# A change to a kernel

A Trainium2 kernel in raw Bass. Each change is traced through the code before it is run; then its result is given, and at the end why.

## The kernel

This version passes the check below.

~~~python
from contextlib import ExitStack
import concourse.bass as bass
from concourse import mybir
F32 = mybir.dt.float32
F32R = mybir.dt.float32r
I32 = mybir.dt.int32
ALU = mybir.AluOpType
ACT = mybir.ActivationFunctionType
P = 128
DMA = 16
LOOKED_UP = 7
TILES_PER_TURN = 4
ROW_SLOTS = 2
GROUP = 4
QUADS = 4
ONEHOT_SLOTS = 4
def features_by_way(table_rows):
    by_size = sorted(range(len(table_rows)), key=lambda f: (table_rows[f], f))
    looked_up = sorted(by_size[:LOOKED_UP])
    return [f for f in range(len(table_rows)) if f not in looked_up], looked_up
def pair_blocks(features, chunk_rows):
    shapes = []
    def cover(first, n):
        if n <= 4:
            shapes.append((first, n - 1, first + 1, n - 1))
            return
        a = n // 2
        for j in range(0, n - a, chunk_rows // a):
            shapes.append((first, a, first + a + j, min(chunk_rows // a, n - a - j)))
        cover(first, a)
        cover(first + a, n - a)
    cover(0, features)
    shapes.sort(key=lambda b: -b[1] * b[3])
    used, blocks = [], []
    for i, n, j, m in shapes:
        fits = [c for c in range(len(used)) if used[c] + n * m <= chunk_rows]
        if not fits:
            fits = [len(used)]
            used.append(0)
        blocks.append((i, n, j, m, fits[0], used[fits[0]]))
        used[fits[0]] += n * m
    return blocks, used
def dlrm_tower(nc, x_t, ids, ids_looked, gathered, looked, w1, b1, w2, b2, w3, y_out):
    B = ids.shape[0]
    D = x_t.shape[0]
    NGATHER, NLOOK = len(gathered), len(looked)
    F = NGATHER + NLOOK
    NF = F + 1
    H1, H2 = w1.shape[1], w2.shape[1]
    N1, N2 = H1 // P, H2 // P
    TILES = B // P
    TURNS = TILES // TILES_PER_TURN
    TURN = TILES_PER_TURN * P
    HALF = 2 * P
    GROUPS = [list(range(f, min(f + GROUP, NGATHER))) for f in range(0, NGATHER, GROUP)]
    NG = len(GROUPS)
    BANK_SAMPLES = P // 2
    ROUNDS = BANK_SAMPLES // QUADS
    TABLE_P = 125
    CHUNKS = looked[0][1].shape[0] // TABLE_P
    ONEHOTS = NLOOK * CHUNKS
    assert D == P and TILES_PER_TURN == 4 and TILES % TILES_PER_TURN == 0 and NG == 5 and N1 == 4 and NLOOK == 7
    assert ROUNDS * F * 4 <= 2048 and CHUNKS == 8 and ONEHOT_SLOTS == 4
    assert all(table.shape[0] == TABLE_P * CHUNKS for _, table in looked)
    z_moves, k_rows = pair_blocks(NF, P)
    KZ = len(k_rows)
    MOVED = DMA * len(z_moves)
    with ExitStack() as ctx:
        def sb(name, shape, dt=F32):
            return ctx.enter_context(nc.sbuf_tensor(name, shape, dt))
        def psum(name, shape):
            return ctx.enter_context(nc.psum_tensor(name, shape, F32))
        def sem(name):
            return ctx.enter_context(nc.semaphore(name))
        identity = sb("identity", [P, P])
        x_sb = sb("x_sb", [P, 2, HALF])
        idx_all = sb("idx_all", [P, TILES, F], I32)
        idx = sb("idx", [P, TILES_PER_TURN, F], I32)
        rows = sb("rows", [P, ROW_SLOTS, NGATHER, D])
        emb = sb("emb", [P, TILES_PER_TURN, P, NF])
        dots = sb("dots", [P, F * HALF])
        h1 = sb("h1", [P, N1 * HALF])
        dots_ijs = [dots[first:first + F, :].rearrange("i (j s) -> i j s", s=HALF) for first in (0, 32)]
        h1_nb = h1[:, :].rearrange("p (n b) -> p n b", b=HALF)
        z = sb("z", [P, 2, KZ, HALF])
        w1_sb = sb("w1_sb", [P, KZ + 1, H1])
        w2_sb = sb("w2_sb", [P, N1, H2])
        w3_sb = sb("w3_sb", [P, N2])
        b1_sb = sb("b1_sb", [P, N1])
        b2_sb = sb("b2_sb", [P, N2])
        h2 = sb("h2", [P, N2, HALF])
        y_sb = sb("y_sb", [1, HALF])
        table_hi = sb("table_hi", [TABLE_P, NLOOK, CHUNKS * D], F32R)
        table_lo = sb("table_lo", [TABLE_P, NLOOK, CHUNKS * D], F32R)
        ids_sb = sb("ids_sb", [P, NLOOK, TURN], I32)
        row_of = sb("row_of", [P, CHUNKS])
        onehot = sb("onehot", [TABLE_P, ONEHOT_SLOTS, TURN], F32R)
        fit = F * HALF // (CHUNKS * D)
        raw = [(dots, k) if k < fit else (h1, k - fit) for k in range(NLOOK)]
        raw = [where[0:TABLE_P, k * CHUNKS * D:(k + 1) * CHUNKS * D] for where, k in raw]
        turned = [psum(f"turned{i}", [P, 512]) for i in range(2)]
        dot_ps = [psum(f"dot_ps{i}", [P, 512]) for i in range(2)]
        looked_ps = psum("looked_ps", [P, TURN])
        h1_ps = psum("h1_ps", [P, N1, HALF])
        h2_ps = psum("h2_ps", [P, N2, HALF])
        h2_flat = h2_ps[:, :, :].rearrange("p n b -> p (n b)")
        y_ps = h1_ps[0:1, 0, :]
        weights_in = sem("weights_in")
        x_in = [sem("x_in_even"), sem("x_in_odd")]
        identity_zero = sem("identity_zero")
        identity_ready = sem("identity_ready")
        row_of_ready = sem("row_of_ready")
        idx_in = sem("idx_in")
        idx_ready = sem("idx_ready")
        rows_in = [[sem(f"rows_in{v}_{g}") for g in range(NG)] for v in range(ROW_SLOTS)]
        table_in = [sem(f"table_in{k}") for k in range(NLOOK)]
        hi_ready = sem("hi_ready")
        lo_ready = sem("lo_ready")
        ids_in = sem("ids_in")
        onehot_ready = sem("onehot_ready")
        onehot_used = sem("onehot_used")
        looked_taken = sem("looked_taken")
        pool_steps = sem("pool_steps")
        sp_steps = sem("sp_steps")
        turned_full = sem("turned_full")
        emb_act = sem("emb_act")
        emb_dve = sem("emb_dve")
        emb_x = sem("emb_x")
        dots_full = [sem(f"dots_full{k}") for k in range(2)]
        dots_act = sem("dots_act")
        dots_dve = sem("dots_dve")
        z_in = [sem("z_in_even"), sem("z_in_odd")]
        h1_full = sem("h1_full")
        h1_ready = sem("h1_ready")
        h2_full = sem("h2_full")
        h2_ready = sem("h2_ready")
        y_full = sem("y_full")
        y_ready = sem("y_ready")
        y_stored = [sem("y_stored_even"), sem("y_stored_odd")]
        def count(value):
            return not isinstance(value, int) or value > 0
        def tiles_before(turn, u):
            return turn * TILES_PER_TURN + u
        def halves_before(turn, u):
            return turn * (TILES_PER_TURN // 2) + u // 2
        def groups_before(turn, u, g):
            return turn * (TILES_PER_TURN * NG) + (u * NG + g)
        def even_groups_before(turn, u, g):
            return turn * (TILES_PER_TURN * NG // 2) + (u * NG + g + 1) // 2
        def odd_groups_before(turn, u, g):
            return turn * (TILES_PER_TURN * NG // 2) + (u * NG + g) // 2
        def is_even(u, g):
            return (u * NG + g) % 2 == 0
        in_h2_bank = (2, 5)
        bank_before = {0: 6 - NLOOK, 1: 0, 2: 5 - NLOOK, 3: 1, 4: 3, 5: 2, 6: 4}
        def in_turns(eng):
            yield 0
            with eng.Fori(1, TURNS) as turn:
                yield turn
        block = ctx.enter_context(nc.Block())
        @block.sync
        def _(sp):
            def load_ids(turn):
                if count(turn):
                    sp.wait_ge(onehot_ready, turn * ONEHOTS)
                    sp.sem_inc(sp_steps, 1)
                sp.dma_start(ids_sb[:, :, :], ids_looked[:, bass.ds(turn * TURN, TURN)].partition_broadcast(P)) \
                    .then_inc(ids_in, DMA)
            def load_x(half, parity, wait=True):
                if wait:
                    sp.wait_ge(h1_full, (half - 1) * N1)
                    sp.sem_inc(sp_steps, 1)
                sp.dma_start(x_sb[:, parity, :], x_t[:, bass.ds(half * HALF, HALF)]).then_inc(x_in[parity], DMA)
            def move_pairs(turn, parity):
                half = turn * 2 + parity
                sp.wait_ge(dots_act, half * 2 + 2)
                sp.wait_ge(dots_dve, half * 2 + 2)
                sp.sem_inc(sp_steps, 1)
                if count(half - 1):
                    sp.wait_ge(h1_full, (half - 1) * N1)
                for i, n, j, m, chunk, row in z_moves:
                    sp.dma_start(z[row:row + n * m, parity, chunk, :], dots_ijs[parity][i:i + n, j - 1:j - 1 + m, :]) \
                        .then_inc(z_in[parity], DMA)
            def store_y(half, parity):
                sp.wait_ge(y_ready, half + 1)
                sp.sem_inc(sp_steps, 1)
                sp.dma_start(y_out[:, bass.ds(half * HALF, HALF)], y_sb[:, :]).then_inc(y_stored[parity], DMA)
            sp.dma_start(idx_all[:, :, :], ids.rearrange("(t p) f -> p t f", p=P)).then_inc(idx_in, DMA)
            load_ids(0)
            load_x(0, 0, wait=False)
            sp.wait_ge(hi_ready, NLOOK)
            load_x(1, 1, wait=False)
            for c, k in enumerate(k_rows):
                sp.dma_start(w1_sb[0:k, c, :], w1[c * P:c * P + k, :]).then_inc(weights_in, DMA)
            sp.dma_start(w1_sb[:, KZ, :], w1[KZ * P:KZ * P + D, :]).then_inc(weights_in, DMA)
            sp.dma_start(w2_sb[:, :, :], w2.rearrange("(c p) n -> p c n", p=P)).then_inc(weights_in, DMA)
            sp.dma_start(w3_sb[:, :], w3).then_inc(weights_in, DMA)
            sp.dma_start(b1_sb[:, :], b1).then_inc(weights_in, DMA)
            sp.dma_start(b2_sb[:, :], b2).then_inc(weights_in, DMA)
            move_pairs(0, 0)
            with sp.Fori(1, TURNS) as turn:
                load_ids(turn)
                move_pairs(turn - 1, 1)
                load_x(turn * 2, 0)
                store_y(turn * 2 - 2, 0)
                load_x(turn * 2 + 1, 1)
                store_y(turn * 2 - 1, 1)
                move_pairs(turn, 0)
            move_pairs(TURNS - 1, 1)
            store_y(TURNS * 2 - 2, 0)
            store_y(TURNS * 2 - 1, 1)
            sp.wait_ge(y_stored[0], DMA * TURNS)
            sp.wait_ge(y_stored[1], DMA * TURNS)
        WEIGHTS = DMA * (KZ + 1 + 4)
        @block.gpsimd
        def _(pool):
            pool.memset(identity[:, :], 0.0).then_inc(identity_zero, 1)
            pool.wait_ge(identity_zero, 1)
            pool.affine_select(out=identity[:, :], in_=identity[:, :], compare_op=ALU.not_equal, fill=1.0,
                               base=0, pattern=[[-1, P]], channel_multiplier=1).then_inc(identity_ready, 1)
            pool.iota(row_of[:, :], pattern=[[1, CHUNKS]], base=0, channel_multiplier=CHUNKS,
                      allow_small_or_imprecise_dtypes=True).then_inc(row_of_ready, 1)
            def gather(turn, u):
                v = u % ROW_SLOTS
                pool.tensor_copy(idx[:, u, :], idx_all[:, tiles_before(turn, u), :]).then_inc(idx_ready, 1)
                pool.wait_ge(idx_ready, tiles_before(turn, u) + 1)
                pool.sem_inc(pool_steps, 1)
                for g, group in enumerate(GROUPS):
                    before = groups_before(turn, u - ROW_SLOTS, g) + 1
                    if count(before):
                        pool.wait_ge(turned_full, before)
                        pool.sem_inc(pool_steps, 1)
                    for n in group:
                        feature, table = gathered[n]
                        pool.indirect_dma_start(
                            out=rows[:, v, n, :], out_offset=None, in_=table,
                            in_offset=bass.IndirectOffsetOnAxis(ap=idx[:, u, feature:feature + 1], axis=0),
                        ).then_inc(rows_in[v][g], DMA)
            pool.wait_ge(idx_in, DMA)
            for u in range(TILES_PER_TURN):
                gather(0, u)
            with pool.Fori(1, TURNS) as turn:
                for u in range(TILES_PER_TURN):
                    gather(turn, u)
        @block.tensor
        def _(pe):
            def look_up(turn, k, chunks=range(CHUNKS)):
                bank = h2_flat if k in in_h2_bank else looked_ps[:, :]
                if chunks[0] == 0:
                    before = turn * NLOOK + (bank_before[k] + 1)
                    if count(before):
                        pe.wait_ge(looked_taken, before)
                    if not count(turn):
                        pe.wait_ge(hi_ready, k + 1)
                        pe.wait_ge(lo_ready, k + 1)
                for c in chunks:
                    slot = onehot[:, c % ONEHOT_SLOTS, :]
                    pe.wait_ge(onehot_ready, turn * ONEHOTS + (k * CHUNKS + c + 1))
                    pe.matmul(bank, table_hi[:, k, c * D:(c + 1) * D], slot, start=c == 0, stop=False)
                    pe.matmul(bank, table_lo[:, k, c * D:(c + 1) * D], slot,
                              start=False, stop=c == CHUNKS - 1).then_inc(onehot_used, 1)
            def transpose_group(turn, u, g):
                group, v = GROUPS[g], u % ROW_SLOTS
                pe.wait_ge(rows_in[v][g], halves_before(turn, u) * (DMA * len(group)) + DMA * len(group))
                if is_even(u, g):
                    bank, taken, before = turned[0], emb_act, even_groups_before(turn, u, g)
                else:
                    bank, taken, before = turned[1], emb_dve, odd_groups_before(turn, u, g)
                if count(before):
                    pe.wait_ge(taken, before)
                for n, f in enumerate(group):
                    last = pe.transpose(bank[:, n * P:(n + 1) * P], rows[:, v, f, :], identity[:, :])
                last.then_inc(turned_full, 1)
            def dot_quarter(turn, u, q):
                k = q // 2
                if q == 0:
                    pe.wait_ge(looked_taken, turn * NLOOK + NLOOK)
                    pe.wait_ge(emb_act, even_groups_before(turn, u, NG))
                    pe.wait_ge(emb_dve, odd_groups_before(turn, u, NG))
                    pe.wait_ge(emb_x, tiles_before(turn, u) + 1)
                if q % 2 == 0 and count(tiles_before(turn, u)):
                    pe.wait_ge((dots_act, dots_dve)[k], tiles_before(turn, u))
                for n in range(ROUNDS // 2 * QUADS):
                    r, a = ROUNDS // 2 * (q % 2) + n // QUADS, n % QUADS
                    s = k * BANK_SAMPLES + r * QUADS + a
                    last = pe.matmul(dot_ps[k][32 * a:32 * a + F, r * F:(r + 1) * F],
                                     emb[:, u, s, 0:F], emb[:, u, s, 1:NF], start=True, stop=True)
                if q % 2 == 1:
                    last.then_inc(dots_full[k], 1)
            def dot_tile(turn, u):
                for q in range(4):
                    dot_quarter(turn, u, q)
            def transpose_and_dot(turn, u, dots_u):
                for g in range(3):
                    transpose_group(turn, u, g)
                    dot_quarter(turn, dots_u, g)
                transpose_group(turn, u, 3)
                transpose_group(turn, u, 4)
                dot_quarter(turn, dots_u, 3)
            def transpose_and_look_up(turn, u, k):
                for g in range(NG):
                    transpose_group(turn, u, g)
                    if g < 4:
                        look_up(turn, k, range(2 * g, 2 * g + 2))
            def layer1(turn, parity):
                pe.wait_ge(z_in[parity], turn * MOVED + MOVED)
                if parity == 1:
                    pe.wait_ge(y_ready, turn * 2 + 1)
                for n in range(N1):
                    for c, k in enumerate(k_rows):
                        pe.matmul(h1_ps[:, n, :], w1_sb[0:k, c, n * P:(n + 1) * P], z[0:k, parity, c, :],
                                  start=c == 0, stop=False)
                    pe.matmul(h1_ps[:, n, :], w1_sb[:, KZ, n * P:(n + 1) * P], x_sb[:, parity, :],
                              start=False, stop=True).then_inc(h1_full, 1)
            def layer2(half):
                for n in range(N2):
                    for c in range(N1):
                        if n == 0:
                            pe.wait_ge(h1_ready, half * N1 + c + 1)
                        last = pe.matmul(h2_ps[:, n, :], w2_sb[:, c, n * P:(n + 1) * P], h1_nb[:, c, :],
                                         start=c == 0, stop=c == N1 - 1)
                    last.then_inc(h2_full, 1)
            def layer3(half):
                for c in range(N2):
                    pe.wait_ge(h2_ready, half * N2 + c + 1)
                    last = pe.matmul(y_ps, w3_sb[:, c:c + 1], h2[:, c, :], start=c == 0, stop=c == N2 - 1)
                last.then_inc(y_full, 1)
            pe.wait_ge(identity_ready, 1)
            for turn in in_turns(pe):
                if count(turn):
                    layer1(turn - 1, 0)
                look_up(turn, 0)
                if count(turn):
                    layer2(turn * 2 - 2)
                transpose_and_look_up(turn, 0, 1)
                if count(turn):
                    layer3(turn * 2 - 2)
                look_up(turn, 2)
                if count(turn):
                    layer1(turn - 1, 1)
                look_up(turn, 3)
                if count(turn):
                    layer2(turn * 2 - 1)
                transpose_and_look_up(turn, 1, 4)
                if count(turn):
                    layer3(turn * 2 - 1)
                look_up(turn, 5)
                transpose_and_look_up(turn, 2, 6)
                dot_tile(turn, 0)
                dot_tile(turn, 1)
                transpose_and_dot(turn, 3, 2)
                dot_tile(turn, 3)
                if not count(turn):
                    pe.wait_ge(weights_in, WEIGHTS)
            layer1(TURNS - 1, 0)
            layer2(TURNS * 2 - 2)
            layer3(TURNS * 2 - 2)
            layer1(TURNS - 1, 1)
            layer2(TURNS * 2 - 1)
            layer3(TURNS * 2 - 1)
        def copy_group(eng, copy, turn, u, g, done):
            eng.wait_ge(turned_full, groups_before(turn, u, g) + 1)
            if g < 2:
                if count(turn):
                    eng.wait_ge(dots_full[1], tiles_before(turn - 1, u) + 1)
            group = GROUPS[g]
            source = turned[0 if is_even(u, g) else 1][:, 0:len(group) * P].rearrange("d (f s) -> d f s", s=P)
            target = emb[:, u, :, group[0]:group[-1] + 1].rearrange("d s f -> d f s")
            copy(target, source).then_inc(done, 1)
        def copy_dots(eng, copy, turn, u, k, done):
            eng.wait_ge(dots_full[k], tiles_before(turn, u) + 1)
            if u % 2 == 0 and count(turn):
                eng.wait_ge(z_in[u // 2], turn * MOVED)
            first = (u % 2) * P + k * BANK_SAMPLES
            for a in range(QUADS):
                source = dot_ps[k][32 * a:32 * a + F, 0:ROUNDS * F].rearrange("i (r j) -> i j r", j=F)
                target = dots_ijs[u // 2][:, :, first + a:first + BANK_SAMPLES:QUADS]
                last = copy(target, source)
            last.then_inc(done, 1)
        @block.scalar
        def _(act):
            def copy(target, source):
                return act.activation(target, source, ACT.Copy)
            def take_looked_up(turn, k):
                act.wait_ge(onehot_used, turn * ONEHOTS + (k + 1) * CHUNKS)
                if k == 0 and count(turn):
                    act.wait_ge(dots_full[1], tiles_before(turn, 0))
                source = (h2_flat if k in in_h2_bank else looked_ps[:, :]).rearrange("d (u s) -> d u s", s=P)
                copy(emb[:, :, :, NGATHER + k], source).then_inc(looked_taken, 1)
            def copy_groups(turn, u, groups=range(NG)):
                for g in groups:
                    if is_even(u, g):
                        copy_group(act, copy, turn, u, g, emb_act)
            def relu1(half):
                for n in range(N1):
                    act.wait_ge(h1_full, half * N1 + (n // 2 * 2 + 2))
                    act.activation(h1_nb[:, n, :], h1_ps[:, n, :], ACT.Relu,
                                   bias=b1_sb[:, n:n + 1]).then_inc(h1_ready, 1)
            def relu2(half):
                for n in range(N2):
                    act.wait_ge(h2_full, half * N2 + (n // 2 * 2 + 2))
                    act.activation(h2[:, n, :], h2_ps[:, n, :], ACT.Relu,
                                   bias=b2_sb[:, n:n + 1]).then_inc(h2_ready, 1)
            def copy_y(turn, parity):
                act.wait_ge(y_full, turn * 2 + (parity + 1))
                if count(turn + parity):
                    act.wait_ge(y_stored[1 - parity], (turn + parity) * DMA)
                act.activation(y_sb[:, :], y_ps, ACT.Copy).then_inc(y_ready, 1)
            for k, (_, table) in enumerate(looked):
                act.dma_start(raw[k], table.rearrange("(p c) d -> p (c d)", c=CHUNKS)).then_inc(table_in[k], DMA)
            for k in range(NLOOK):
                act.wait_ge(table_in[k], DMA)
                copy(table_hi[:, k, :], raw[k]).then_inc(hi_ready, 1)
            for turn in in_turns(act):
                if count(turn):
                    relu1(turn * 2 - 2)
                take_looked_up(turn, 0)
                if count(turn):
                    relu2(turn * 2 - 2)
                copy_groups(turn, 0)
                take_looked_up(turn, 1)
                if count(turn):
                    copy_y(turn - 1, 0)
                take_looked_up(turn, 2)
                if count(turn):
                    relu1(turn * 2 - 1)
                take_looked_up(turn, 3)
                if count(turn):
                    relu2(turn * 2 - 1)
                copy_groups(turn, 1)
                take_looked_up(turn, 4)
                if count(turn):
                    copy_y(turn - 1, 1)
                take_looked_up(turn, 5)
                copy_groups(turn, 2)
                take_looked_up(turn, 6)
                copy_dots(act, copy, turn, 0, 0, dots_act)
                copy_dots(act, copy, turn, 1, 0, dots_act)
                copy_groups(turn, 3, range(0, 2))
                copy_dots(act, copy, turn, 2, 0, dots_act)
                copy_groups(turn, 3, range(2, NG))
                copy_dots(act, copy, turn, 3, 0, dots_act)
                if not count(turn):
                    act.wait_ge(weights_in, WEIGHTS)
            relu1(TURNS * 2 - 2)
            relu2(TURNS * 2 - 2)
            copy_y(TURNS - 1, 0)
            relu1(TURNS * 2 - 1)
            relu2(TURNS * 2 - 1)
            copy_y(TURNS - 1, 1)
        @block.vector
        def _(dve):
            def copy(target, source):
                return dve.tensor_copy(target, source)
            def make_onehots(turn, k, chunks):
                if k == 0 and chunks[0] == 0:
                    dve.wait_ge(ids_in, turn * DMA + DMA)
                for c in chunks:
                    n = k * CHUNKS + c
                    if not count(turn) and c == 0:
                        dve.wait_ge(hi_ready, k + 1)
                        dve.tensor_tensor(table_lo[:, k, :], raw[k], table_hi[:, k, :].bitcast(F32),
                                          ALU.subtract).then_inc(lo_ready, 1)
                    if count(turn * ONEHOTS + (n + 1 - ONEHOT_SLOTS)):
                        dve.wait_ge(onehot_used, turn * ONEHOTS + (n + 1 - ONEHOT_SLOTS))
                    dve.tensor_scalar(onehot[:, c % ONEHOT_SLOTS, :], ids_sb[0:TABLE_P, k, :],
                                      row_of[0:TABLE_P, c:c + 1], None, ALU.is_equal).then_inc(onehot_ready, 1)
            def copy_x(turn, u):
                dve.wait_ge(x_in[u // 2], turn * DMA + DMA)
                if count(turn):
                    dve.wait_ge(dots_full[1], tiles_before(turn - 1, u) + 1)
                copy(emb[:, u, :, F], x_sb[:, u // 2, (u % 2) * P:(u % 2 + 1) * P]).then_inc(emb_x, 1)
            def copy_groups(turn, u, groups=range(NG)):
                for g in groups:
                    if not is_even(u, g):
                        copy_group(dve, copy, turn, u, g, emb_dve)
            def copy_groups_and_make_onehots(turn, u, k):
                make_onehots(turn, k, range(ONEHOT_SLOTS))
                for g in range(NG):
                    copy_groups(turn, u, [g])
                    if g in (1, 2):
                        make_onehots(turn, k, range(2 * g + 2, 2 * g + 4))
            dve.wait_ge(row_of_ready, 1)
            for turn in in_turns(dve):
                make_onehots(turn, 0, range(CHUNKS))
                copy_groups_and_make_onehots(turn, 0, 1)
                make_onehots(turn, 2, range(CHUNKS))
                make_onehots(turn, 3, range(CHUNKS))
                copy_groups_and_make_onehots(turn, 1, 4)
                copy_x(turn, 0)
                copy_x(turn, 1)
                make_onehots(turn, 5, range(CHUNKS))
                copy_groups_and_make_onehots(turn, 2, 6)
                copy_x(turn, 2)
                copy_x(turn, 3)
                copy_dots(dve, copy, turn, 0, 1, dots_dve)
                copy_dots(dve, copy, turn, 1, 1, dots_dve)
                copy_groups(turn, 3)
                copy_dots(dve, copy, turn, 2, 1, dots_dve)
                copy_dots(dve, copy, turn, 3, 1, dots_dve)
def kernel(**inputs):
    import numpy as np
    import concourse.bacc as bacc
    from concourse.bass_utils import run_bass_kernel_spmd
    ids = np.asarray(inputs["ids"])
    n_samples, n_tables = ids.shape
    names = [f"tbl_{f}" for f in range(n_tables)]
    arrays = {name: np.ascontiguousarray(inputs[name]) for name in names + ["ids", "W_top2"]}
    gathered, looked_up = features_by_way([arrays[name].shape[0] for name in names])
    order = gathered + looked_up + [n_tables]
    row = {pair: n for n, pair in enumerate(zip(*np.triu_indices(n_tables + 1, k=1)))}
    blocks, used = pair_blocks(n_tables + 1, P)
    w_top1 = np.asarray(inputs["W_top1"])
    w1 = np.zeros(((len(used) + 1) * P, w_top1.shape[1]), w_top1.dtype)
    for i, n, j, m, chunk, first in blocks:
        for a in range(n):
            for b in range(m):
                if i + a < j + b:
                    pair = order[i + a], order[j + b]
                    w1[chunk * P + first + a * m + b] = w_top1[row[min(pair), max(pair)]]
    w1[len(used) * P:] = w_top1[len(row):]
    arrays["w1"] = w1
    arrays["ids_looked"] = np.ascontiguousarray(ids.T[np.array(looked_up)])
    arrays["x_t"] = np.ascontiguousarray(np.asarray(inputs["r_dense_x"]).T)
    arrays["b1"] = np.ascontiguousarray(np.asarray(inputs["b_top1"]).reshape(-1, P).T)
    arrays["b2"] = np.ascontiguousarray(np.asarray(inputs["b_top2"]).reshape(-1, P).T)
    arrays["w3"] = np.ascontiguousarray(np.asarray(inputs["W_top3"]).reshape(-1, P).T)
    arrays = {f"in_{name}": a for name, a in arrays.items()}
    nc = bacc.Bacc("TRN2", target_bir_lowering=False, num_devices=1)
    d = {name: nc.dram_tensor(name, a.shape, mybir.dt.from_np(a.dtype), kind="ExternalInput").ap()
         for name, a in arrays.items()}
    y = nc.dram_tensor("y", (1, n_samples), F32, kind="ExternalOutput").ap()
    dlrm_tower(nc, d["in_x_t"], d["in_ids"], d["in_ids_looked"], [(f, d[f"in_tbl_{f}"]) for f in gathered],
               [(f, d[f"in_tbl_{f}"]) for f in looked_up], d["in_w1"], d["in_b1"], d["in_W_top2"], d["in_b2"],
               d["in_w3"], y)
    r = run_bass_kernel_spmd(nc, [arrays], core_ids=[0])
    return np.asarray(r.results[0]["y"]).reshape(n_samples, 1)
~~~

## The check

Each version is built for the chip and then run in the instruction-level simulator with its race detector on. The run must end, and the outputs must be finite and agree with the reference within bounds. A version can fail by a data race, a semaphore race, a deadlock, NaN or inf, wrong values, a read of memory that it has not written, or a refusal by the build. The simulator fills memory that was never written with NaN and refuses most reads of bytes that still belong to an earlier tile.

## Change 1, to the kernel above

~~~diff
--- before.py
+++ after.py
@@ -63,8 +63,9 @@
     assert ROUNDS * F * 4 <= 2048 and CHUNKS == 8 and ONEHOT_SLOTS == 4
     assert all(table.shape[0] == TABLE_P * CHUNKS for _, table in looked)
     z_moves, k_rows = pair_blocks(NF, P)
+    k_rows.append(D)
     KZ = len(k_rows)
-    MOVED = DMA * len(z_moves)
+    MOVED = DMA * (len(z_moves) + 1)
     with ExitStack() as ctx:
         def sb(name, shape, dt=F32):
             return ctx.enter_context(nc.sbuf_tensor(name, shape, dt))
@@ -83,13 +84,13 @@
         dots_ijs = [dots[first:first + F, :].rearrange("i (j s) -> i j s", s=HALF) for first in (0, 32)]
         h1_nb = h1[:, :].rearrange("p (n b) -> p n b", b=HALF)
         z = sb("z", [P, 2, KZ, HALF])
-        w1_sb = sb("w1_sb", [P, KZ + 1, H1])
+        w1_sb = sb("w1_sb", [P, KZ, H1])
         w2_sb = sb("w2_sb", [P, N1, H2])
         w3_sb = sb("w3_sb", [P, N2])
         b1_sb = sb("b1_sb", [P, N1])
         b2_sb = sb("b2_sb", [P, N2])
         h2 = sb("h2", [P, N2, HALF])
-        y_sb = sb("y_sb", [1, HALF])
+        y_sb = dots[64:65, 0:HALF]
         table_hi = sb("table_hi", [TABLE_P, NLOOK, CHUNKS * D], F32R)
         table_lo = sb("table_lo", [TABLE_P, NLOOK, CHUNKS * D], F32R)
         ids_sb = sb("ids_sb", [P, NLOOK, TURN], I32)
@@ -104,7 +105,7 @@
         h1_ps = psum("h1_ps", [P, N1, HALF])
         h2_ps = psum("h2_ps", [P, N2, HALF])
         h2_flat = h2_ps[:, :, :].rearrange("p n b -> p (n b)")
-        y_ps = h1_ps[0:1, 0, :]
+        y_ps = [looked_ps[0:1, 0:HALF], h1_ps[0:1, 0, :]]
         weights_in = sem("weights_in")
         x_in = [sem("x_in_even"), sem("x_in_odd")]
         identity_zero = sem("identity_zero")
@@ -151,8 +152,10 @@
             return turn * (TILES_PER_TURN * NG // 2) + (u * NG + g) // 2
         def is_even(u, g):
             return (u * NG + g) % 2 == 0
-        in_h2_bank = (2, 5)
-        bank_before = {0: 6 - NLOOK, 1: 0, 2: 5 - NLOOK, 3: 1, 4: 3, 5: 2, 6: 4}
+        looked_banks = [looked_ps[:, :], h2_flat]
+        last_in_bank = [max(k for k in range(NLOOK) if k % 2 == bank) - NLOOK for bank in range(2)]
+        def looked_before(turn, k):
+            return turn * NLOOK + ((k - 2 if k >= 2 else last_in_bank[k]) + 1)
         def in_turns(eng):
             yield 0
             with eng.Fori(1, TURNS) as turn:
@@ -166,9 +169,10 @@
                     sp.sem_inc(sp_steps, 1)
                 sp.dma_start(ids_sb[:, :, :], ids_looked[:, bass.ds(turn * TURN, TURN)].partition_broadcast(P)) \
                     .then_inc(ids_in, DMA)
-            def load_x(half, parity, wait=True):
-                if wait:
-                    sp.wait_ge(h1_full, (half - 1) * N1)
+            def load_x(turn, parity):
+                half = turn * 2 + parity
+                if count(turn):
+                    sp.wait_ge(emb_x, turn * TILES_PER_TURN + (2 * parity + 2 - TILES_PER_TURN))
                     sp.sem_inc(sp_steps, 1)
                 sp.dma_start(x_sb[:, parity, :], x_t[:, bass.ds(half * HALF, HALF)]).then_inc(x_in[parity], DMA)
             def move_pairs(turn, parity):
@@ -181,37 +185,43 @@
                 for i, n, j, m, chunk, row in z_moves:
                     sp.dma_start(z[row:row + n * m, parity, chunk, :], dots_ijs[parity][i:i + n, j - 1:j - 1 + m, :]) \
                         .then_inc(z_in[parity], DMA)
-            def store_y(half, parity):
+                sp.dma_start(z[:, parity, KZ - 1, :], x_t[:, bass.ds(half * HALF, HALF)]).then_inc(z_in[parity], DMA)
+            def store_y(turn, parity):
+                half = turn * 2 + parity
                 sp.wait_ge(y_ready, half + 1)
                 sp.sem_inc(sp_steps, 1)
-                sp.dma_start(y_out[:, bass.ds(half * HALF, HALF)], y_sb[:, :]).then_inc(y_stored[parity], DMA)
+                sp.dma_start(y_out[:, bass.ds(half * HALF, HALF)], y_sb).then_inc(y_stored[parity], DMA)
             sp.dma_start(idx_all[:, :, :], ids.rearrange("(t p) f -> p t f", p=P)).then_inc(idx_in, DMA)
             load_ids(0)
-            load_x(0, 0, wait=False)
+            load_x(0, 0)
             sp.wait_ge(hi_ready, NLOOK)
-            load_x(1, 1, wait=False)
+            load_x(0, 1)
             for c, k in enumerate(k_rows):
                 sp.dma_start(w1_sb[0:k, c, :], w1[c * P:c * P + k, :]).then_inc(weights_in, DMA)
-            sp.dma_start(w1_sb[:, KZ, :], w1[KZ * P:KZ * P + D, :]).then_inc(weights_in, DMA)
             sp.dma_start(w2_sb[:, :, :], w2.rearrange("(c p) n -> p c n", p=P)).then_inc(weights_in, DMA)
             sp.dma_start(w3_sb[:, :], w3).then_inc(weights_in, DMA)
             sp.dma_start(b1_sb[:, :], b1).then_inc(weights_in, DMA)
             sp.dma_start(b2_sb[:, :], b2).then_inc(weights_in, DMA)
             move_pairs(0, 0)
-            with sp.Fori(1, TURNS) as turn:
+            def turn_of(turn):
                 load_ids(turn)
+                load_x(turn, 0)
+                load_x(turn, 1)
                 move_pairs(turn - 1, 1)
-                load_x(turn * 2, 0)
-                store_y(turn * 2 - 2, 0)
-                load_x(turn * 2 + 1, 1)
-                store_y(turn * 2 - 1, 1)
+                if count(turn - 1):
+                    store_y(turn - 2, 1)
                 move_pairs(turn, 0)
+                store_y(turn - 1, 0)
+            turn_of(1)
+            with sp.Fori(2, TURNS) as turn:
+                turn_of(turn)
             move_pairs(TURNS - 1, 1)
-            store_y(TURNS * 2 - 2, 0)
-            store_y(TURNS * 2 - 1, 1)
+            store_y(TURNS - 2, 1)
+            store_y(TURNS - 1, 0)
+            store_y(TURNS - 1, 1)
             sp.wait_ge(y_stored[0], DMA * TURNS)
             sp.wait_ge(y_stored[1], DMA * TURNS)
-        WEIGHTS = DMA * (KZ + 1 + 4)
+        WEIGHTS = DMA * (KZ + 4)
         @block.gpsimd
         def _(pool):
             pool.memset(identity[:, :], 0.0).then_inc(identity_zero, 1)
@@ -245,9 +255,9 @@
         @block.tensor
         def _(pe):
             def look_up(turn, k, chunks=range(CHUNKS)):
-                bank = h2_flat if k in in_h2_bank else looked_ps[:, :]
+                bank = looked_banks[k % 2]
                 if chunks[0] == 0:
-                    before = turn * NLOOK + (bank_before[k] + 1)
+                    before = looked_before(turn, k)
                     if count(before):
                         pe.wait_ge(looked_taken, before)
                     if not count(turn):
@@ -271,93 +281,92 @@
                 for n, f in enumerate(group):
                     last = pe.transpose(bank[:, n * P:(n + 1) * P], rows[:, v, f, :], identity[:, :])
                 last.then_inc(turned_full, 1)
-            def dot_quarter(turn, u, q):
+            def dot_quarter(turn, u, q, step=None):
                 k = q // 2
-                if q == 0:
-                    pe.wait_ge(looked_taken, turn * NLOOK + NLOOK)
-                    pe.wait_ge(emb_act, even_groups_before(turn, u, NG))
-                    pe.wait_ge(emb_dve, odd_groups_before(turn, u, NG))
-                    pe.wait_ge(emb_x, tiles_before(turn, u) + 1)
-                if q % 2 == 0 and count(tiles_before(turn, u)):
-                    pe.wait_ge((dots_act, dots_dve)[k], tiles_before(turn, u))
                 for n in range(ROUNDS // 2 * QUADS):
+                    if step is not None and n % (2 * QUADS) == 0:
+                        step(q * (ROUNDS // 4) + n // (2 * QUADS))
+                    if n == 0 and q == 0:
+                        pe.wait_ge(looked_taken, turn * NLOOK + NLOOK)
+                        pe.wait_ge(emb_act, even_groups_before(turn, u, NG))
+                        pe.wait_ge(emb_dve, odd_groups_before(turn, u, NG))
+                        pe.wait_ge(emb_x, tiles_before(turn, u) + 1)
+                    if n == 0 and q % 2 == 0 and count(tiles_before(turn, u)):
+                        pe.wait_ge((dots_act, dots_dve)[k], tiles_before(turn, u))
                     r, a = ROUNDS // 2 * (q % 2) + n // QUADS, n % QUADS
                     s = k * BANK_SAMPLES + r * QUADS + a
                     last = pe.matmul(dot_ps[k][32 * a:32 * a + F, r * F:(r + 1) * F],
                                      emb[:, u, s, 0:F], emb[:, u, s, 1:NF], start=True, stop=True)
                 if q % 2 == 1:
                     last.then_inc(dots_full[k], 1)
-            def dot_tile(turn, u):
+            def dot_tile(turn, u, step):
                 for q in range(4):
-                    dot_quarter(turn, u, q)
-            def transpose_and_dot(turn, u, dots_u):
+                    dot_quarter(turn, u, q, step)
+            def transpose_and_dot(turn, u, dots_u, step):
                 for g in range(3):
                     transpose_group(turn, u, g)
-                    dot_quarter(turn, dots_u, g)
+                    dot_quarter(turn, dots_u, g, step)
                 transpose_group(turn, u, 3)
                 transpose_group(turn, u, 4)
-                dot_quarter(turn, dots_u, 3)
+                dot_quarter(turn, dots_u, 3, step)
             def transpose_and_look_up(turn, u, k):
                 for g in range(NG):
                     transpose_group(turn, u, g)
                     if g < 4:
                         look_up(turn, k, range(2 * g, 2 * g + 2))
-            def layer1(turn, parity):
-                pe.wait_ge(z_in[parity], turn * MOVED + MOVED)
-                if parity == 1:
-                    pe.wait_ge(y_ready, turn * 2 + 1)
-                for n in range(N1):
-                    for c, k in enumerate(k_rows):
-                        pe.matmul(h1_ps[:, n, :], w1_sb[0:k, c, n * P:(n + 1) * P], z[0:k, parity, c, :],
-                                  start=c == 0, stop=False)
-                    pe.matmul(h1_ps[:, n, :], w1_sb[:, KZ, n * P:(n + 1) * P], x_sb[:, parity, :],
-                              start=False, stop=True).then_inc(h1_full, 1)
-            def layer2(half):
-                for n in range(N2):
-                    for c in range(N1):
-                        if n == 0:
-                            pe.wait_ge(h1_ready, half * N1 + c + 1)
-                        last = pe.matmul(h2_ps[:, n, :], w2_sb[:, c, n * P:(n + 1) * P], h1_nb[:, c, :],
-                                         start=c == 0, stop=c == N1 - 1)
-                    last.then_inc(h2_full, 1)
-            def layer3(half):
+            def layer1_step(turn, parity, n):
+                block, c = n // KZ, n % KZ
+                k = k_rows[c]
+                if n == 0:
+                    pe.wait_ge(z_in[parity], turn * MOVED + MOVED)
+                last = pe.matmul(h1_ps[:, block, :], w1_sb[0:k, c, block * P:(block + 1) * P], z[0:k, parity, c, :],
+                                 start=c == 0, stop=c == KZ - 1)
+                if c == KZ - 1:
+                    last.then_inc(h1_full, 1)
+            def layer2_step(turn, parity, n):
+                if n < N1 * N2:
+                    block, c = n // N1, n % N1
+                    if block == 0:
+                        pe.wait_ge(h1_ready, turn * (2 * N1) + (parity * N1 + c + 1))
+                    last = pe.matmul(h2_ps[:, block, :], w2_sb[:, c, block * P:(block + 1) * P], h1_nb[:, c, :],
+                                     start=c == 0, stop=c == N1 - 1)
+                    if c == N1 - 1:
+                        last.then_inc(h2_full, 1)
+            def layer3(turn, parity):
                 for c in range(N2):
-                    pe.wait_ge(h2_ready, half * N2 + c + 1)
-                    last = pe.matmul(y_ps, w3_sb[:, c:c + 1], h2[:, c, :], start=c == 0, stop=c == N2 - 1)
+                    pe.wait_ge(h2_ready, turn * (2 * N2) + (parity * N2 + c + 1))
+                    last = pe.matmul(y_ps[parity], w3_sb[:, c:c + 1], h2[:, c, :], start=c == 0, stop=c == N2 - 1)
                 last.then_inc(y_full, 1)
             pe.wait_ge(identity_ready, 1)
             for turn in in_turns(pe):
                 if count(turn):
-                    layer1(turn - 1, 0)
+                    steps = [lambda n: layer1_step(turn - 1, 0, n), lambda n: layer2_step(turn - 1, 0, n),
+                             lambda n: layer1_step(turn - 1, 1, n), lambda n: layer2_step(turn - 1, 1, n)]
+                else:
+                    steps = [None] * 4
                 look_up(turn, 0)
-                if count(turn):
-                    layer2(turn * 2 - 2)
                 transpose_and_look_up(turn, 0, 1)
-                if count(turn):
-                    layer3(turn * 2 - 2)
                 look_up(turn, 2)
-                if count(turn):
-                    layer1(turn - 1, 1)
                 look_up(turn, 3)
-                if count(turn):
-                    layer2(turn * 2 - 1)
                 transpose_and_look_up(turn, 1, 4)
-                if count(turn):
-                    layer3(turn * 2 - 1)
                 look_up(turn, 5)
-                transpose_and_look_up(turn, 2, 6)
-                dot_tile(turn, 0)
-                dot_tile(turn, 1)
-                transpose_and_dot(turn, 3, 2)
-                dot_tile(turn, 3)
-                if not count(turn):
+                look_up(turn, 6)
+                dot_tile(turn, 0, steps[0])
+                transpose_and_dot(turn, 2, 1, steps[1])
+                if count(turn):
+                    layer3(turn - 1, 0)
+                transpose_and_dot(turn, 3, 2, steps[2])
+                dot_tile(turn, 3, steps[3])
+                if count(turn):
+                    layer3(turn - 1, 1)
+                else:
                     pe.wait_ge(weights_in, WEIGHTS)
-            layer1(TURNS - 1, 0)
-            layer2(TURNS * 2 - 2)
-            layer3(TURNS * 2 - 2)
-            layer1(TURNS - 1, 1)
-            layer2(TURNS * 2 - 1)
-            layer3(TURNS * 2 - 1)
+            for parity in range(2):
+                for n in range(N1 * KZ):
+                    layer1_step(TURNS - 1, parity, n)
+                for n in range(N1 * N2):
+                    layer2_step(TURNS - 1, parity, n)
+                layer3(TURNS - 1, parity)
         def copy_group(eng, copy, turn, u, g, done):
             eng.wait_ge(turned_full, groups_before(turn, u, g) + 1)
             if g < 2:
@@ -385,14 +394,14 @@
                 act.wait_ge(onehot_used, turn * ONEHOTS + (k + 1) * CHUNKS)
                 if k == 0 and count(turn):
                     act.wait_ge(dots_full[1], tiles_before(turn, 0))
-                source = (h2_flat if k in in_h2_bank else looked_ps[:, :]).rearrange("d (u s) -> d u s", s=P)
+                source = looked_banks[k % 2].rearrange("d (u s) -> d u s", s=P)
                 copy(emb[:, :, :, NGATHER + k], source).then_inc(looked_taken, 1)
             def copy_groups(turn, u, groups=range(NG)):
                 for g in groups:
                     if is_even(u, g):
                         copy_group(act, copy, turn, u, g, emb_act)
-            def relu1(half):
-                for n in range(N1):
+            def relu1(half, blocks=range(N1)):
+                for n in blocks:
                     act.wait_ge(h1_full, half * N1 + (n // 2 * 2 + 2))
                     act.activation(h1_nb[:, n, :], h1_ps[:, n, :], ACT.Relu,
                                    bias=b1_sb[:, n:n + 1]).then_inc(h1_ready, 1)
@@ -405,42 +414,45 @@
                 act.wait_ge(y_full, turn * 2 + (parity + 1))
                 if count(turn + parity):
                     act.wait_ge(y_stored[1 - parity], (turn + parity) * DMA)
-                act.activation(y_sb[:, :], y_ps, ACT.Copy).then_inc(y_ready, 1)
+                act.activation(y_sb, y_ps[parity], ACT.Copy).then_inc(y_ready, 1)
             for k, (_, table) in enumerate(looked):
                 act.dma_start(raw[k], table.rearrange("(p c) d -> p (c d)", c=CHUNKS)).then_inc(table_in[k], DMA)
             for k in range(NLOOK):
                 act.wait_ge(table_in[k], DMA)
                 copy(table_hi[:, k, :], raw[k]).then_inc(hi_ready, 1)
             for turn in in_turns(act):
-                if count(turn):
-                    relu1(turn * 2 - 2)
                 take_looked_up(turn, 0)
-                if count(turn):
-                    relu2(turn * 2 - 2)
                 copy_groups(turn, 0)
                 take_looked_up(turn, 1)
-                if count(turn):
-                    copy_y(turn - 1, 0)
                 take_looked_up(turn, 2)
-                if count(turn):
-                    relu1(turn * 2 - 1)
                 take_looked_up(turn, 3)
-                if count(turn):
-                    relu2(turn * 2 - 1)
                 copy_groups(turn, 1)
                 take_looked_up(turn, 4)
-                if count(turn):
-                    copy_y(turn - 1, 1)
                 take_looked_up(turn, 5)
-                copy_groups(turn, 2)
                 take_looked_up(turn, 6)
                 copy_dots(act, copy, turn, 0, 0, dots_act)
+                if count(turn):
+                    relu1(turn * 2 - 2, range(0, 2))
+                    relu1(turn * 2 - 2, range(2, N1))
+                copy_groups(turn, 2, range(0, 2))
                 copy_dots(act, copy, turn, 1, 0, dots_act)
+                if count(turn):
+                    relu2(turn * 2 - 2)
+                copy_groups(turn, 2, range(2, NG))
+                if count(turn):
+                    copy_y(turn - 1, 0)
                 copy_groups(turn, 3, range(0, 2))
                 copy_dots(act, copy, turn, 2, 0, dots_act)
+                if count(turn):
+                    relu1(turn * 2 - 1, range(0, 2))
                 copy_groups(turn, 3, range(2, NG))
+                if count(turn):
+                    relu1(turn * 2 - 1, range(2, N1))
                 copy_dots(act, copy, turn, 3, 0, dots_act)
-                if not count(turn):
+                if count(turn):
+                    relu2(turn * 2 - 1)
+                    copy_y(turn - 1, 1)
+                else:
                     act.wait_ge(weights_in, WEIGHTS)
             relu1(TURNS * 2 - 2)
             relu2(TURNS * 2 - 2)
@@ -490,13 +502,13 @@
                 copy_x(turn, 0)
                 copy_x(turn, 1)
                 make_onehots(turn, 5, range(CHUNKS))
-                copy_groups_and_make_onehots(turn, 2, 6)
+                make_onehots(turn, 6, range(CHUNKS))
+                copy_dots(dve, copy, turn, 0, 1, dots_dve)
                 copy_x(turn, 2)
                 copy_x(turn, 3)
-                copy_dots(dve, copy, turn, 0, 1, dots_dve)
-                copy_dots(dve, copy, turn, 1, 1, dots_dve)
-                copy_groups(turn, 3)
-                copy_dots(dve, copy, turn, 2, 1, dots_dve)
+                for u in (2, 3):
+                    copy_groups(turn, u)
+                    copy_dots(dve, copy, turn, u - 1, 1, dots_dve)
                 copy_dots(dve, copy, turn, 3, 1, dots_dve)
 def kernel(**inputs):
     import numpy as np
~~~

### Trace

1. The hunks, in order.
 - `k_rows.append(D)`: KZ grows by one and MOVED by one DMA.
 - `w1_sb` becomes [P, KZ, H1]; `z` grows a chunk; `y_sb` becomes `dots[64:65, 0:HALF]`.
 - `y_ps` becomes two places: `looked_ps[0:1, 0:HALF]` for parity 0, `h1_ps[0:1, 0, :]` for parity 1.
 - Look-up banks alternate by `k % 2`; `looked_before` replaces `bank_before`.
 - SP: `load_x` waits on `emb_x`, `move_pairs` also moves x into z, `store_y` is reordered, `turn_of(1)` is peeled.
 - PE: layers 1 and 2 become steps inside the dot tiles; layer 3 moves to mid-turn and turn end; the epilogue is a loop.
 - ACT and DVE: relus, `copy_y`, group copies and dots copies are reordered to match.

2. Shapes and steps. NG == 5 and NLOOK == 7 put F in 24..27; F = 26 is taken for the figures. `pair_blocks(27, 128)` gives blocks 117, 65, 49, 42, then 12s, 9s and 4s, 365 rows in 3 chunks, so KZ = 4 after the append. Steps per dot tile are `q * 4 + n // 8`, 0..15, and N1*KZ = 16, so layer 1 fits. Layer 2 needs 8 (N2 = 2, as `h2_flat` is a 512-column bank) and is guarded. The last chunk of w1 is rows 384..511, the x rows. WEIGHTS = DMA*(4+4) matches four w1 loads plus four others.

3. Space. z grows 2048 B per partition, `w1_sb` is unchanged (it had KZ+1 chunks), `y_sb` gives back 1024 B. In bytes: identity 512, x 2048, idx 416, rows 19456, emb 55296, dots 26624, h1 4096, z 8192, w1 8192, w2 4096, small weights 32, h2 2048, tables 57344, ids 14336, row_of 32, onehot 8192. The sum is 210912, plus 104 per tile for `idx_all`. With 16 tiles this is 212576, under about 212,800. The batch size is not printed; 32 tiles would have put even the earlier version at 213216, over that limit, so 16 tiles or fewer is consistent.

4. Does `y_sb` in dots meet other writers? `copy_dots` writes partitions 0..25 and 32..57, and y uses 64. `raw[0]` does include partition 64, but its readers precede `hi_ready` and `lo_ready`, which PE waits for before any `y_full`. Successive stores are kept apart by `act.wait_ge(y_stored[1 - parity], (turn + parity) * DMA)`. Closed.

5. SP for turns 1 and 2. `load_x(1, 0)` waits for `emb_x >= 2` and `load_x(1, 1)` for 4, after the only remaining readers, `copy_x`. `move_pairs(0, 1)` needs dots counts 4. `move_pairs(1, 0)` needs dots counts 6 and `h1_full >= 4`, both produced before `copy_y(0, 0)`. `store_y(0, 0)` then frees `copy_y(0, 1)`. In turn 2, `move_pairs(1, 1)` needs `h1_full >= 8`, reached in turn 1's tiles. No cycle appears.

6. Does the engine order in a middle turn block? ACT runs `copy_dots` 0, relu1, group 0 of u=2, `copy_dots` 1, relu2, groups 2 and 4. PE's layer 2 steps 0..7 fall in the first two quarters of tile 1, so `h2_full` comes before PE's transpose of group 4 needs group 2 taken. For u=3, ACT's first two relu1 blocks need steps 0..7, issued by the quarter that also completes `dots_full[0]`. DVE takes groups 0, 2, 4 before `copy_dots` 2. All progress.

7. Bank reuse inside a turn.
 - `looked_ps`: layer 3 of parity 0 follows `looked_taken >= turn*7+7`. Its y is copied before ACT's group 1 of u=3, and PE waits for that `emb_act` count before tile 3, thus before the next `look_up(turn, 0)`. The Trainium skill's PSUM page says ScalarE's queue is strict FIFO, which carries this.
 - `h2_ps`: layer 3 waits for all `h2_ready` before the bank is reused.
 - `h1_ps`: layer 2 waits for all four `h1_ready` before layer 1 of the other parity.

8. `h1_ps` block 0 also holds y for parity 1. The write is layer 3 of `(turn - 1, 1)`, at the end of a turn; the read is `act.activation(y_sb, y_ps[parity], ACT.Copy)`. What holds back the next layer 1? Between two loop turns, PE first runs look-ups waiting for `looked_taken >= turn*7+1`. ACT raises that after the earlier `copy_y`, so step 0 in tile 0 is ordered even though `step(...)` comes before that tile's own waits.

9. The last trip, with 16 tiles and TURNS = 4. Turn 3 ends on PE with `layer3(2, 1)`, writing `h1_ps[0:1, 0, :]` and raising `y_full` to 6. The next PE work is the epilogue's `layer1_step(3, 0, 0)`. Its only wait is `pe.wait_ge(z_in[parity], turn * MOVED + MOVED)`, that is `z_in[0] >= 4*MOVED`. Then it issues a `start=True` matmul into `h1_ps[:, 0, :]`, the same bytes.

10. Could `z_in[0] >= 4*MOVED` imply that `copy_y(2, 1)` is done? It comes from `move_pairs(3, 0)`, which waits for dots counts 14 and `h1_full >= 20`. Those are tiles 0 and 1 of turn 3 and layer 1 of half 4. SP reaches it after `store_y(1, 1)`, which needs only `y_ready >= 4`. None of this needs y of half 5, whose copy raises `y_ready` to 6. SP's `store_y(2, 1)` comes later still.

11. Could other PE waits cover it? `layer3(2, 1)` waits for `h2_ready`, which ACT raises before `copy_y(2, 1)`. The `weights_in` wait is only in the first turn. The old `if parity == 1: pe.wait_ge(y_ready, turn * 2 + 1)` is removed with nothing in its place. The first wait tied to later ACT work is layer 2's `h1_ready`, after all 16 layer 1 matmuls. `copy_y(2, 1)` can start only after `y_full`, just as PE goes on to the overwriting matmul. The ACT read and PE write of `h1_ps` bank 0, partition 0, are unordered. The PSUM page of the Trainium skill says the hardware does not arbitrate two engines on one bank and quadrant. With three turns or more the result does not depend on the exact tile count: the epilogue always follows a turn that ended with that layer 3.

12. Remaining epilogue: parity 0's y goes to `looked_ps`, away from layer 1 of parity 1, and relu waits cover `h1_ps` and `h2_ps`. The one fault found is the read of y for half 2*TURNS-3 against the epilogue's first layer 1 matmul. It is present on every schedule and would also corrupt values, but an unordered access is met first. The forecast is a data race in PSUM.

Verdict before the run: it fails with a data race (chance of passing: 4 in 100).

### Result

The version failed with a data race.

~~~text
PsumBankConflict: PSUM bank conflict (core 0): Activation READ(h1_ps) and the earlier PE WRITE(h1_ps) both use PSUM bank 5, partitions 0-31, and nothing orders them: the earlier instruction is PE instruction #2964 and engine Activation is only synchronized with PE instructions through #2956.
Prior Instruction I-2889 :  PE Matmult out=[dt.float32@h1_ps_set+256:[[1024, 128], [1, 256]]] in=[dt.float32@z_set+768:[[2048, 128], [1, 256]], dt.float32@w1_sb_set+1664:[[2048, 128], [1, 128]]] start_tensor_calc=False stop_tensor_calc=True tile_size=(128, 128) tile_position=(0, 0)  update:S[h1_full]++1
Current Instruction I-3218 : ACT Activation wait:S[y_stored_even]>=R[Activation_tmp_3215] out=[dt.float32@dots_set+425984:[[6656, 1], [1, 256]]] in=[dt.float32@h1_ps_set:[[1024, 1], [1, 256]], 0, 1, 0] func=ActivationFunctionType.Copy  update:S[y_ready]++1
~~~

## Trying a fix

Step 11's fault: with four turns, PE #2956 is `layer3(2, 1)`'s last matmul and #2964 the epilogue's eighth, `h1_ps` block 1 in the same bank; the `y_stored_even` Copy reads block 0. Before its loop, the epilogue must wait for all 2*TURNS-2 earlier y copies.

~~~diff
--- before.py
+++ after.py
@@ -362,4 +362,5 @@
                 else:
                     pe.wait_ge(weights_in, WEIGHTS)
+            pe.wait_ge(y_ready, TURNS * 2 - 2)
             for parity in range(2):
                 for n in range(N1 * KZ):
~~~

The wait counts `copy_y(TURNS - 2, 1)`, so its read precedes the first epilogue matmul. That copy needs only `store_y(TURNS - 2, 0)`, which SP reaches from work already issued, so no cycle forms. The next `y_ready` increment follows the epilogue's own `layer3`, hence the wait. In the loop, the look-ups already order this read. No space is added. A value or count fault in the epilogue, hidden so far, is the small remaining risk. Chance of passing: 92 in 100.

The patched version passed the check.

The pass confirms that the added wait orders the reported read and shows no second fault; the patched version was not run on a chip. It cures the fault and keeps the change, giving up only the overlap of the loop's last y copy with the epilogue's first matmuls. `layer1_step` at parity 0, `n == 0` could hold the wait, redundantly in the loop. "needs only `store_y(TURNS - 2, 0)`" omits `act.wait_ge(y_full, ...)`, which the loop's last `layer3` meets.

## Why change 1 failed

The deciding rule is from the message and the Trainium skill's PSUM page: two engines on one bank and quadrant must be ordered. In the passing kernel, parity 1's y was also in `h1_ps`, but `look_up(turn, 5)`, `look_up(turn, 6)` and the `looked_taken` wait followed `layer3`, and ACT took those look-ups after `copy_y`. By that page a chip can raise `PSUM_COLLISION` and return wrong reads, and the y itself may be overwritten; not run.

The trace in hindsight. The forecast was right, and steps 9 to 11 decided it. The removed `y_ready` wait that step 11 cites stood only before parity 1's layer 1 and counted the y of parity 0, so keeping it would not have ordered this write. Step 9 names the first epilogue matmul and the message a later one in the same bank.

Step 5's "both produced before `copy_y(0, 0)`" is not assured for `dots_dve`: nothing orders DVE's `copy_dots` of tile 1 before that copy. It does not wait for that copy either, so step 5's conclusion stands. The message's instruction numbers support four turns: 700 matmuls and transposes in turn 0 and 752 in each of three more make 2956. Step 12's "would also corrupt values" is not shown by any run.

The printed offsets confirm KZ = 4 (2048 elements per partition of z) and F = 26 (6656 / 256). The patched version's pass supports the closures of steps 4 to 8 in the simulator only.

To carry over. When layers are moved to the end of a loop body, follow the last trip into the epilogue: work that sat between a PSUM result's write and the next use of its bank may have supplied the ordering, and the epilogue may lack it.
